# A change to a kernel

A Trainium2 kernel in raw Bass. Each change is traced through the code before it is run; then its result is given, and at the end why.

## The inputs

From the reference program:

~~~python
kernel_name = 'mk_prb_d2_jaxref_r4_50a30c'
~~~

The reference program's inputs, by name, type and shape:

~~~text
L0_attn_x: float32 [1, 4096, 256]
L0_attn_w_qkv: float32 [768, 256]
L0_attn_w_out: float32 [256, 256]
L0_attn_b_out: float32 [256]
L0_attn_proj: float32 [8, 32, 128]
L0_ffn_weight: float32 [256, 256]
L0_ffn_bias: float32 [256]
L1_attn_Wq: float32 [256, 256]
L1_attn_bq: float32 [256]
L1_attn_Wk: float32 [256, 256]
L1_attn_bk: float32 [256]
L1_attn_Wv: float32 [256, 256]
L1_attn_bv: float32 [256]
L1_attn_Wo: float32 [256, 256]
L1_attn_bo: float32 [256]
L1_attn_W1: float32 [256, 1024]
L1_attn_b1: float32 [1024]
L1_attn_W2: float32 [1024, 256]
L1_attn_b2: float32 [256]
L1_attn_g1: float32 [256]
L1_attn_beta1: float32 [256]
L1_attn_g2: float32 [256]
L1_attn_beta2: float32 [256]
L1_ffn_Wfc_s: float32 [256, 1024]
L1_ffn_bfc_s: float32 [1024]
L1_ffn_Wproj_s: float32 [1024, 256]
L1_ffn_bproj_s: float32 [256]
L1_ffn_Wr: float32 [256, 8]
L1_ffn_Wfc: float32 [8, 256, 1024]
L1_ffn_bfc: float32 [8, 1024]
L1_ffn_Wproj: float32 [8, 1024, 256]
L1_ffn_bproj: float32 [8, 256]
~~~

## The kernel

This version passes the check below. Parts that the changes do not touch are left out, as marked.

~~~python
from contextlib import ExitStack
import concourse.bass as bass
from concourse import mybir
f32 = mybir.dt.float32
bf16 = mybir.dt.bfloat16
u32 = mybir.dt.uint32
ALU = mybir.AluOpType
ACT = mybir.ActivationFunctionType
AX = mybir.AxisListType
P = 128
N_TOK = 4096
D = 256
DC = D // P
BLK = 512
NB = N_TOK // BLK
TPB = BLK // P
EPS = 1e-5
H0, HD0, F0 = 8, 32, 128
WIN = 32
QB = 32
FP6_MAX = 7.5
H1, HD1 = 16, 16
HG = 4
NG = H1 // HG
PARTS = 3
# ... lines 26 to 32 stand in the diff
HC = HID // P
NE = 8
def semaphores(nc, ctx, phase, names):
    return {n: ctx.enter_context(nc.semaphore(f"{phase}_{n}")) for n in names.split()}
class Chain:
    def __init__(self, eng, sem):
        self.eng, self.sem, self.base, self.n = eng, sem, 0, 0
    def step(self, ins):
        self.n += 1
        ins.then_inc(self.sem, 1)
        self.eng.wait_ge(self.sem, self.base + self.n)
    def mark(self, ins):
        self.n += 1
        ins.then_inc(self.sem, 1)
def wait_alone(eng, sem, value, spare):
    eng.wait_ge(sem, value)
    eng.sem_inc(spare, 1)
def start_at_one(eng, *sems):
    for s in sems:
        eng.sem_inc(s, 1)
# ... lines 53 to 56 left out
BANKS = 4
FRONT_CHAIN = 58
def front(nc, io, scr):
    with ExitStack() as ctx:
        def sb(name, shape, dt=f32):
            return ctx.enter_context(nc.sbuf_tensor("f_" + name, shape, dt))
        S = semaphores(nc, ctx, "f", "w_load x_load x2_load tab_load consts ident_ok "
                 "chain pchain a_filled a_drained d_filled d_drained "
# ... lines 65 to 87 left out
        X = sb("X", [P, TPB, D])
# ... lines 89 to 99 left out
        QP = sb("QP", [P, H0, 2, BLK])
# ... lines 101 to 110 left out
        parts = sb("parts", [P, PARTS, 4, BLK], bf16)
# ... lines 112 to 127 left out
        D_V, D_WIN, D_ATT, D_OUT, D_GATE, D_QK, D_VA = 0, 2, 10, 14, 16, 18, 26
# ... lines 129 to 131 left out
        def _(sp):
# ... lines 133 to 156 left out
            def rows(t, i):
                return t[bass.ds(i * BLK, BLK), :].rearrange("(t p) c -> p t c", p=P)
            with sp.Fori(0, NB) as i:
                sp.wait_ge(S["xn_ready"], i * TPB + 1)
                sp.dma_start(X[:], rows(io["x"], i)).then_inc(S["x_load"], 16)
# ... lines 162 to 164 left out
                sp.dma_start(tab[:], io["rope"][:, :, bass.ds(i * BLK, BLK)]).then_inc(S["tab_load"], 16)
# ... lines 166 to 169 left out
                sp.dma_start(scr["xn1T"][:, bass.ds(i * BLK, BLK)].rearrange("(c p) n -> p c n", p=P),
                             xn1T[:]).then_inc(S["store_t"], 16)
                sp.wait_ge(S["gates_ready"], i + 1)
                sp.dma_start(scr["gates"][bass.ds(i * BLK, BLK), :].rearrange("(t p) c -> p t c", p=P),
                             gates[:]).then_inc(S["store_g"], 16)
                sp.wait_ge(S["d_drained"], i * D_USES + BANKS + D_USES)
                sp.dma_start(scr["va"][bass.ds(i * BLK, BLK), :].rearrange("(t p) c -> p t c", p=P),
                             va[:].rearrange("p t h e -> p t (h e)")).then_inc(S["store_v"], 16)
                wait_alone(sp, S["lo_ready"], (i + 1) * 4 + 1, S["spare"])
                for n, name in enumerate(("qparts", "kparts")):
                    for r in range(PARTS):
                        sp.dma_start(
                            scr[name][r, :, bass.ds(i * BLK, BLK)].rearrange("(c p) n -> p c n", p=P),
# ... lines 183 to 189 left out
        def _(pool):
            c = Chain(pool, S["pchain"])
            nc.gpsimd.memset(projp[:], 0.0).then_inc(S["consts"], 1)
            c.step(nc.gpsimd.memset(ident[:], 0.0))
            c.step(nc.gpsimd.affine_select(out=ident[:], in_=ident[:], compare_op=ALU.not_equal, fill=1.0,
                                           base=0, pattern=[[-1, P]], channel_multiplier=1))
            c.step(nc.gpsimd.memset(winmask[:], 1.0))
            wv3 = winmask[:].rearrange("p (w e) -> p w e", e=WIN)
            c.step(nc.gpsimd.affine_select(out=wv3, in_=wv3, compare_op=ALU.is_ge, fill=0.0,
                                           base=0, pattern=[[-WIN, P // WIN], [0, WIN]], channel_multiplier=1))
            c.step(nc.gpsimd.affine_select(out=wv3, in_=wv3, compare_op=ALU.is_ge, fill=0.0,
                                           base=WIN - 1, pattern=[[WIN, P // WIN], [0, WIN]], channel_multiplier=-1))
# ... lines 202 to 206 left out
            with pool.Fori(0, NB) as i:
                c.base, c.n = 7 + i * 2, 0
# ... lines 209 to 214 left out
                for m in range(4):
                    pool.wait_ge(S["hi_ready"], i * 4 + m + 1)
                    nc.gpsimd.tensor_tensor(rc[:, m, :], rc[:, m, :], parts[:, 0, m, :], ALU.subtract).then_inc(S["r1_ready"], 1)
                for m in range(4):
                    pool.wait_ge(S["mid_ready"], i * 4 + m + 1)
                    nc.gpsimd.tensor_tensor(parts[:, 2, m, :], rc[:, m, :], parts[:, 1, m, :], ALU.subtract).then_inc(S["lo_ready"], 1)
        @block.scalar
        def _(act):
            act.sem_inc(S["a_drained"], BANKS)
            act.sem_inc(S["feat"], 2)
# ... lines 225 to 227 left out
            with act.Fori(0, NB) as i:
# ... lines 229 to 239 left out
                for u in range(2 * H0):
                    act.wait_ge(S["a_filled"], fil + A_FEAT + u + 1)
                    act.wait_ge(S["feat"], i * 2 * H0 + u + 1)
                    nc.scalar.activation(E[:, u % 2, :], abank(DC + A_FEAT + u), ACT.Exp)
# ... lines 244 to 249 left out
                nc.scalar.activation(gt[1][:], gt[0][:], ACT.Exp).then_inc(S["gate_e_out"], 1)
                for k in range(DC):
                    act.wait_ge(S["a_filled"], fil + A_ZT + k + 1)
                    nc.scalar.activation(zT[:, k, :], abank(DC + A_ZT + k), ACT.Identity,
                                         bias=be1c[:, k:k + 1], scale=g1c[:, k:k + 1]).then_inc(S["a_drained"], 1)
# ... lines 255 to 262 left out
        def _(dve):
            c = Chain(dve, S["chain"])
            V = nc.vector
            dve.sem_inc(S["d_drained"], BANKS)
            def fp6(src, dst, t1, t2, n):
# ... lines 268 to 270 left out
                c.step(V.tensor_reduce(sc[:, 0:g], s3, AX.X, ALU.max, apply_absolute_value=True))
# ... lines 272 to 281 left out
            def norm(src, dst, k, i):
                for t in range(TPB):
                    c.mark(V.bn_stats(st[:, t, :], src[:, t, :]))
                wait_alone(dve, S["chain"], c.base + c.n, S["spare"])
                for t in range(TPB):
                    c.mark(V.bn_aggr(mv[:, t, :], st[:, t, :]))
                dve.wait_ge(S["chain"], c.base + c.n)
# ... lines 289 to 300 left out
            with dve.Fori(0, NB) as i:
                c.base, c.n = pre + i * FRONT_CHAIN, 0
                dfil = i * D_USES
                dve.wait_ge(S["x_load"], 16 * i + 16)
                for ins in norm(X, XN, 0, i):
# ... lines 306 to 318 left out
                for h in range(H0):
                    dve.wait_ge(S["d_filled"], dfil + D_WIN + h + 1)
                    m3 = winmask[:].unsqueeze(1).to_broadcast([P, TPB, P])
                    V.tensor_tensor(SW[:, h, :, :], dbank(D_WIN + h).rearrange("p (t k) -> p t k", t=TPB), m3,
                                    ALU.mult).then_inc(S["d_drained"], 1)
                for k in range(DC):
# ... lines 325 to 327 left out
                    V.tensor_tensor(attT[:, k, :], dbank(D_ATT + 2 * k), rden[:, k, :], ALU.mult).then_inc(S["d_drained"], 2)
# ... lines 329 to 349 left out
                c.step(V.tensor_reduce(g1s[0][:], lg, AX.X, ALU.max))
                V.tensor_tensor(gt[0][:], lg, bcast(g1s[0][:], NE), ALU.subtract).then_inc(S["d_drained"], 2)
                dve.wait_ge(S["gate_e_out"], i + 1)
                c.step(V.tensor_reduce(g1s[0][:], gt[1][:], AX.X, ALU.add))
                c.step(V.reciprocal(g1s[0][:], g1s[0][:]))
                c.step(V.tensor_tensor(gt[1][:], gt[1][:], bcast(g1s[0][:], NE), ALU.mult))
                for k, (src, one) in enumerate(((gt[1], gt[2]), (gt[3], gt[4]))):
                    c.step(V.tensor_reduce(g1s[1][:], src[:], AX.X, ALU.max))
                    c.step(V.tensor_tensor(one[:], src[:], bcast(g1s[1][:], NE), ALU.is_equal))
                    c.step(V.tensor_tensor(one[:], one[:], idxkey[:], ALU.mult))
                    c.step(V.tensor_reduce(g1s[2][:], one[:], AX.X, ALU.max))
                    c.step(V.tensor_tensor(one[:], one[:], bcast(g1s[2][:], NE), ALU.is_equal))
                    if k == 0:
                        c.step(V.scalar_tensor_tensor(gt[3][:], one[:], -2.0, src[:], ALU.mult, ALU.add))
                c.step(V.tensor_tensor(gt[2][:], gt[2][:], gt[4][:], ALU.add))
                c.step(V.tensor_tensor(gt[2][:], gt[2][:], gt[1][:], ALU.mult))
                c.step(V.tensor_reduce(g1s[1][:], gt[2][:], AX.X, ALU.add))
                c.step(V.reciprocal(g1s[1][:], g1s[1][:]))
                dve.wait_ge(S["store_g"], i * 16 + 1)
                V.tensor_tensor(gates[:], gt[2][:], bcast(g1s[1][:], NE), ALU.mult).then_inc(S["gates_ready"], 1)
                dve.wait_ge(S["tab_load"], 16 * i + 16)
                for m in range(4):
                    for s in range(2):
# ... lines 373 to 379 left out
                        V.scalar_tensor_tensor(dst, dbank(u), bqk[:, 2 * m + s:2 * m + s + 1], tab[:, s, :],
                                               ALU.add, ALU.mult).then_inc(S["d_drained"], 1)
# ... lines 382 to 390 left out
        def _(pe):
            T = nc.tensor
            pe.wait_ge(S["ident_ok"], 1)
            pe.wait_ge(S["wq_ready"], 1)
            for k in range(DC):
                pe.wait_ge(S["a_drained"], k + 1)
                for o in range(DC):
                    last = T.transpose(abank(k)[:, o * P:(o + 1) * P], wraw[:, o, k * P:(k + 1) * P], ident[:])
                last.then_inc(S["a_filled"], 1)
            with pe.Fori(0, NB) as i:
                abase, dbase = i * A_USES + DC, i * D_USES
                def transposes(src, use, k):
                    pe.wait_ge(S["a_drained"], abase + use + k + 1)
                    for t in range(TPB):
                        last = T.transpose(abank(DC + use + k)[:, t * P:(t + 1) * P], src[:, t, k * P:(k + 1) * P], ident[:])
                    last.then_inc(S["a_filled"], 1)
# ... lines 407 to 412 left out
                for m in range(2 * DC):
# ... lines 414 to 416 left out
                    for k in range(DC):
                        last = T.matmul(abank(DC + A_QK + m), wqkv[:, k, m * P:(m + 1) * P], xnT[:, k, :],
                                        start=k == 0, stop=k == DC - 1)
                    last.then_inc(S["a_filled"], 1)
                for t in range(TPB):
                    if t % 2 == 0:
                        pe.wait_ge(S["d_drained"], dbase + D_V + t // 2 + 1)
                    for k in range(DC):
                        last = T.matmul(dbank(D_V + t // 2)[:, t % 2 * D:(t % 2 + 1) * D], xnT[:, k, t * P:(t + 1) * P],
                                        wqkv[:, k, 2 * D:3 * D], start=k == 0, stop=k == DC - 1)
                    if t % 2:
                        last.then_inc(S["d_filled"], 1)
                for u in range(2 * H0):
# ... lines 430 to 433 left out
                    T.matmul(abank(DC + A_FEAT + u), projp[:, h, :], qkT[:, DC * s + h // 4, :],
                             start=True, stop=True).then_inc(S["a_filled"], 1)
                for h in range(H0):
                    pe.wait_ge(S["d_drained"], dbase + D_WIN + h + 1)
                    pe.wait_ge(S["feat"], i * 2 * H0 + 2 + 2 * h + 2)
                    for t in range(TPB):
                        last = T.matmul(dbank(D_WIN + h)[:, t * P:(t + 1) * P], QP[:, h, 1, t * P:(t + 1) * P],
                                        QP[:, h, 0, t * P:(t + 1) * P], start=True, stop=True)
                    last.then_inc(S["d_filled"], 1)
                pe.wait_ge(S["d_drained"], dbase + BANKS + D_WIN + H0)
                for k in range(DC):
                    pe.wait_ge(S["d_drained"], dbase + D_ATT + 2 * k + 2)
                    for s in range(2):
                        for t in range(TPB):
                            for j in range(4):
                                h = 4 * k + j
                                lhs = ones32[:] if s else v0[:, t, h * HD0:(h + 1) * HD0]
                                last = T.matmul(dbank(D_ATT + 2 * k + s)[j * HD0:(j + 1) * HD0, t * P:(t + 1) * P],
                                                lhs, SW[:, h, t, :], start=True, stop=True)
                        last.then_inc(S["d_filled"], 1)
                for t in range(TPB):
# ... lines 455 to 458 left out
                    for k in range(DC):
                        T.matmul(dbank(D_OUT + t // 2)[:, t % 2 * D:(t % 2 + 1) * D], attT[:, k, t * P:(t + 1) * P],
                                 wout[:, k, :], start=k == 0, stop=False)
                    for k in range(DC):
                        last = T.matmul(dbank(D_OUT + t // 2)[:, t % 2 * D:(t % 2 + 1) * D], xdT[:, k, t * P:(t + 1) * P],
                                        wdT[:, k, :], start=False, stop=k == DC - 1)
                    if t % 2:
                        last.then_inc(S["d_filled"], 1)
# ... lines 467 to 471 left out
                for t in range(TPB):
                    for k in range(DC):
                        last = T.matmul(dbank(D_GATE)[:, t * NE:(t + 1) * NE], xn1T[:, k, t * P:(t + 1) * P], wr[:, k, :],
                                        start=k == 0, stop=k == DC - 1)
                last.then_inc(S["d_filled"], 2)
# ... lines 477 to 479 left out
                for m in range(4):
                    for s in range(2):
# ... lines 482 to 486 left out
                        for k in range(DC):
                            last = T.matmul(dbank(u), wqk[:, k, w0:w0 + P], zT[:, k, :], start=k == 0, stop=k == DC - 1)
                        last.then_inc(S["d_filled"], 1)
                for t in range(TPB):
                    if t % 2 == 0:
                        pe.wait_ge(S["d_drained"], dbase + D_VA + t // 2 + 1)
                    for k in range(DC):
                        last = T.matmul(dbank(D_VA + t // 2)[:, t % 2 * D:(t % 2 + 1) * D], zT[:, k, t * P:(t + 1) * P],
                                        wv[:, k, :], start=k == 0, stop=k == DC - 1)
                    if t % 2:
                        last.then_inc(S["d_filled"], 1)
def layouts(a):
# ... lines 499 to 501 left out
    col = lambda v: c(v.reshape(-1, P).T)
# ... lines 503 to 509 left out
    return {
        "x": c(a["L0_attn_x"].reshape(N_TOK, D)),
        "wqkvT": c(a["L0_attn_w_qkv"].T), "woutT": c(a["L0_attn_w_out"].T),
# ... lines 513 to 519 left out
        "rope": c(rope), "idxkey": np.tile(np.arange(NE, 0, -1, dtype=np.float32), TPB),
        "Wo": a["L1_attn_Wo"], "bo": a["L1_attn_bo"],
        "W1": a["L1_attn_W1"], "b1c": col(a["L1_attn_b1"]), "W2": a["L1_attn_W2"], "b2": a["L1_attn_b2"],
        "g2c": col(a["L1_attn_g2"]), "be2c": col(a["L1_attn_beta2"]),
        "Wfc_s": a["L1_ffn_Wfc_s"], "bfc_s": col(a["L1_ffn_bfc_s"]),
        "Wproj_s": a["L1_ffn_Wproj_s"], "bproj_s": a["L1_ffn_bproj_s"],
        "Wfc": a["L1_ffn_Wfc"], "bfc": c(a["L1_ffn_bfc"].reshape(NE, HC, P).transpose(2, 0, 1)),
        "Wproj": a["L1_ffn_Wproj"], "bproj": a["L1_ffn_bproj"],
    }
def scratch(nc):
    def dram(name, shape, dt=f32):
        return nc.dram_tensor("scr_" + name, shape, dt).ap()
    return {
        "resid": dram("resid", (N_TOK, D)), "xn1": dram("xn1", (N_TOK, D)), "xn1T": dram("xn1T", (D, N_TOK)),
        "gates": dram("gates", (N_TOK, NE)), "va": dram("va", (N_TOK, H1 * 2 * HD1)),
# ... lines 535 to 543 stand in the diff
            return ctx.enter_context(nc.sbuf_tensor("a_" + name, shape, dt))
# ... lines 545 to 587 stand in the diff
                    rows = slice(HD1 * r, HD1 * (r + 1))
                    heads = slice(G * HG * HD1, (G + 1) * HG * HD1)
                    for b in range(NB):
                        sp.dma_start(QS[j][rows, b * HG * BLK:(b + 1) * HG * BLK].rearrange("e (h n) -> e h n", h=HG),
                                     scr["qparts"][Q_PART[r], heads, b * BLK:(b + 1) * BLK].rearrange(
                                         "(h e) n -> e h n", e=HD1)).then_inc(load[j], 16)
                    sp.dma_start(KS[j][rows, :, :], scr["kparts"][K_PART[r], heads, :].rearrange(
                        "(h e) n -> e h n", e=HD1)).then_inc(load[j], 16)
                w = HG * 2 * HD1
                sp.dma_start(VG[j][:], scr["va"][:, G * w:(G + 1) * w].rearrange(
                    "(k p) c -> p k c", p=P)).then_inc(load[j], 16)
            def store_negmax(n, j, b):
# ... lines 600 to 731 stand in the diff
def tail(nc, io, scr):
    with ExitStack() as ctx:
        acc = ctx.enter_context(nc.sbuf_tensor("t_acc", [P, NB * TPB, D], f32))
        xT = ctx.enter_context(nc.sbuf_tensor("t_xT", [P, DC, N_TOK], f32))
        gates = ctx.enter_context(nc.sbuf_tensor("t_gates", [P, NB * TPB, NE], f32))
        xT_load = ctx.enter_context(nc.semaphore("t_xT_load"))
        feed_forward(nc, io, scr, acc, xT, gates, xT_load)
        experts(nc, io, acc, xT, gates, xT_load)
def feed_forward(nc, io, scr, acc, xT, gates, xT_load):
    with ExitStack() as ctx:
        def sb(name, shape, dt=f32):
            return ctx.enter_context(nc.sbuf_tensor("p_" + name, shape, dt))
        S = semaphores(nc, ctx, "p", "w_load in_load pchain chain ident_ok a_filled a_drained d_filled d_drained "
                 "rstd_in rstd_out z_ready acc_done spare")
        wo = sb("wo", [P, DC, D])
# ... lines 747 to 771 left out
        A_ATT, A_Z, A_H = 0, DC, 2 * DC
# ... lines 773 to 782 left out
        def _(sp):
            start_at_one(sp, S["acc_done"])
            def rows(t, i):
                return t[bass.ds(i * BLK, BLK), :].rearrange("(t p) c -> p t c", p=P)
            for dst, src in weights:
                sp.dma_start(dst, src).then_inc(S["w_load"], 16)
            with sp.Fori(0, NB) as i:
# ... lines 790 to 796 left out
        def _(pool):
            nc.gpsimd.memset(ident[:], 0.0).then_inc(S["pchain"], 1)
            pool.wait_ge(S["pchain"], 1)
            nc.gpsimd.affine_select(out=ident[:], in_=ident[:], compare_op=ALU.not_equal, fill=1.0,
                                    base=0, pattern=[[-1, P]], channel_multiplier=1).then_inc(S["ident_ok"], 1)
            nc.gpsimd.memset(mhalf[:], -0.5).then_inc(S["pchain"], 1)
            pool.wait_ge(S["pchain"], 2)
            with pool.Fori(0, NB) as i:
# ... lines 805 to 807 left out
        def _(act):
            act.sem_inc(S["a_drained"], BANKS)
            act.wait_ge(S["w_load"], 16 * len(weights))
            with act.Fori(0, NB) as i:
# ... lines 812 to 815 left out
                for k in range(DC):
                    act.wait_ge(S["a_filled"], fil + A_Z + k + 1)
                    nc.scalar.activation(zT[:, k, :], abank(A_Z + k), ACT.Identity,
                                         bias=be2c[:, k:k + 1], scale=g2c[:, k:k + 1]).then_inc(S["a_drained"], 1)
# ... lines 820 to 824 left out
        def _(dve):
            V = nc.vector
            c = Chain(dve, S["chain"])
            dve.sem_inc(S["d_drained"], BANKS)
            dve.wait_ge(S["w_load"], 16 * len(weights))
            with dve.Fori(0, NB) as i:
                c.base, c.n = i * FF_CHAIN, 0
# ... lines 832 to 844 left out
                wait_alone(dve, S["chain"], c.base + c.n, S["spare"])
                for t in range(TPB):
                    c.mark(V.bn_aggr(mv[:, t, :], st[:, t, :]))
                dve.wait_ge(S["chain"], c.base + c.n)
                V.tensor_scalar(ve[:], mv[:, :, 1], EPS, None, ALU.add).then_inc(S["rstd_in"], 1)
                dve.wait_ge(S["rstd_out"], i + 1)
                for t in range(TPB):
                    V.tensor_scalar(Y[:, t, :], Y[:, t, :], mv[:, t, 0:1], rstd[:, t:t + 1],
                                    ALU.subtract, ALU.mult).then_inc(S["z_ready"], 1)
                for u in range(2):
                    dve.wait_ge(S["d_filled"], i * FF_D_USES + D_W2 + u + 1)
                    dst = acc[:, bass.ds(i * TPB + 2 * u, 2), :]
# ... lines 857 to 862 left out
        def _(pe):
            T = nc.tensor
            pe.wait_ge(S["ident_ok"], 1)
            pe.wait_ge(S["w_load"], 16 * len(weights))
            with pe.Fori(0, NB) as i:
                abase, dbase = i * FF_A_USES, i * FF_D_USES
                def transposes(src, use, k):
                    pe.wait_ge(S["a_drained"], abase + use + k + 1)
                    for t in range(TPB):
                        last = T.transpose(abank(use + k)[:, t * P:(t + 1) * P], src[:, t, k * P:(k + 1) * P], ident[:])
                    last.then_inc(S["a_filled"], 1)
# ... lines 874 to 877 left out
                for t in range(TPB):
                    if t % 2 == 0:
                        pe.wait_ge(S["d_drained"], dbase + D_WO + t // 2 + 1)
                    for k in range(DC):
                        last = T.matmul(dbank(D_WO + t // 2)[:, t % 2 * D:(t % 2 + 1) * D], attT[:, k, t * P:(t + 1) * P],
                                        wo[:, k, :], start=k == 0, stop=k == DC - 1)
                    if t % 2:
                        last.then_inc(S["d_filled"], 1)
# ... lines 886 to 888 left out
                for m in range(HC):
# ... lines 890 to 892 left out
                    for k in range(DC):
                        last = T.matmul(abank(A_H + m), w1[:, k, m * P:(m + 1) * P], zT[:, k, :],
                                        start=k == 0, stop=k == DC - 1)
                    last.then_inc(S["a_filled"], 1)
                pe.wait_ge(S["a_drained"], abase + BANKS + A_H + HC)
                for t in range(TPB):
                    if t % 2 == 0:
                        pe.wait_ge(S["d_drained"], dbase + D_W2 + t // 2 + 1)
                    for k in range(HC):
                        last = T.matmul(dbank(D_W2 + t // 2)[:, t % 2 * D:(t % 2 + 1) * D], hT[:, k, t * P:(t + 1) * P],
                                        w2[:, k, :], start=k == 0, stop=k == HC - 1)
                    if t % 2:
                        last.then_inc(S["d_filled"], 1)
def experts(nc, io, acc, xT, gates, xT_load):
    with ExitStack() as ctx:
        def sb(name, shape, dt=f32):
            return ctx.enter_context(nc.sbuf_tensor("m_" + name, shape, dt))
        S = semaphores(nc, ctx, "m", "load0 load1 up_done hid_ready down_done down_read acc_done out_store spare")
        load = (S["load0"], S["load1"])
        WF = [sb(f"WF{j}", [P, DC, HID]) for j in range(2)]
        WP = [sb(f"WP{j}", [P, HC, D]) for j in range(2)]
# ... lines 914 to 917 left out
        UP = ctx.enter_context(nc.psum_tensor("m_up", [P, BANKS, BLK], f32))
        DN = ctx.enter_context(nc.psum_tensor("m_dn", [P, BANKS, BLK], f32))
        LOADS = 4
        block = ctx.enter_context(nc.Block())
        @block.sync
        def _(sp):
            start_at_one(sp, S["hid_ready"], S["down_read"], S["acc_done"])
            def fetch(j, wf, wp, bf, bp):
                sp.dma_start(WF[j][:], wf.rearrange("(c p) n -> p c n", p=P)).then_inc(load[j], 16)
                sp.dma_start(WP[j][:], wp.rearrange("(c p) n -> p c n", p=P)).then_inc(load[j], 16)
                sp.dma_start(BF[j][:], bf).then_inc(load[j], 16)
                sp.dma_start(BP[j][:], bp.partition_broadcast(P)).then_inc(load[j], 16)
            def fetch_routed(j, e):
                one = bass.ds(e, 1)
# ... lines 932 to 936 left out
            with sp.Fori(0, NE // 2 - 1) as g:
# ... lines 938 to 945 left out
            with sp.Fori(0, NB) as b:
                sp.wait_ge(S["acc_done"], (NE * NB + b + 1) * TPB + 1)
                sp.dma_start(io["out"][bass.ds(b * BLK, BLK), :].rearrange("(t p) c -> p t c", p=P),
                             acc[:, bass.ds(b * TPB, TPB), :]).then_inc(S["out_store"], 16)
# ... lines 950 to 953 left out
        def _(pe):
            T = nc.tensor
            pe.wait_ge(xT_load, 32)
            def expert(j, e):
                with pe.Fori(0, NB) as b:
                    n = n_of(e, b)
                    def up(m):
# ... lines 961 to 964 left out
                        for k in range(DC):
                            last = T.matmul(UP[:, m % BANKS, :], WF[j][:, k, m * P:(m + 1) * P],
                                            xT[:, k, bass.ds(b * BLK, BLK)], start=k == 0, stop=k == DC - 1)
                        last.then_inc(S["up_done"], 1)
                    def down(m):
                        pe.wait_ge(S["hid_ready"], n * HC + m + 1 + 1)
                        for t in range(TPB):
                            if m == 0:
                                pe.wait_ge(S["down_read"], n * TPB + 1)
                            last = T.matmul(DN[:, t, 0:D], hT[:, m, t * P:(t + 1) * P], WP[j][:, m, :],
                                            start=m == 0, stop=m == HC - 1)
                            if m == HC - 1:
                                last.then_inc(S["down_done"], 1)
# ... lines 978 to 982 left out
            with pe.Fori(0, NE // 2) as g:
                for j in range(2):
                    wait_alone(pe, load[j], (g + 1) * 16 * LOADS, S["spare"])
                    expert(j, 2 * g + j)
            pe.wait_ge(load[0], (NE // 2 + 1) * 16 * LOADS)
            expert(0, NE)
        @block.scalar
        def _(act):
# ... lines 991 to 997 left out
            with act.Fori(0, NE // 2) as g:
                for j in range(2):
                    wait_alone(act, load[j], (g + 1) * 16 * LOADS, S["spare"])
                    expert(j, 2 * g + j)
            act.wait_ge(load[0], (NE // 2 + 1) * 16 * LOADS)
            expert(0, NE)
        @block.vector
        def _(dve):
            V = nc.vector
            dve.wait_ge(xT_load, 32)
            def expert(j, e, routed):
                with dve.Fori(0, NB) as b:
                    n = n_of(e, b)
                    for t in range(TPB):
# ... lines 1012 to 1015 left out
                        if routed:
                            g = gates[:, bass.ds(b * TPB + t, 1), bass.ds(e, 1)].rearrange("p o c -> p (o c)")
                            V.scalar_tensor_tensor(a, tmp[:, t % 2, :], g, a, ALU.mult, ALU.add).then_inc(S["acc_done"], 1)
                        else:
                            V.tensor_tensor(a, tmp[:, t % 2, :], a, ALU.add).then_inc(S["acc_done"], 1)
            with dve.Fori(0, NE // 2) as g:
                for j in range(2):
                    wait_alone(dve, load[j], (g + 1) * 16 * LOADS, S["spare"])
                    expert(j, 2 * g + j, True)
            dve.wait_ge(load[0], (NE // 2 + 1) * 16 * LOADS)
# ... lines 1026 to 1043 left out
~~~

## The check

Each version is built for the chip and then run in the instruction-level simulator with its race detector on. The run must end, and the outputs must be finite and agree with the reference within bounds. A version can fail by a data race, a semaphore race, a deadlock, NaN or inf, wrong values, a read of memory that it has not written, or a refusal by the build. The simulator fills memory that was never written with NaN and refuses most reads of bytes that still belong to an earlier tile.

## Change 1, to the kernel above

~~~diff
--- before.py
+++ after.py
@@ -26,7 +26,6 @@
 Q_PART = (0, 0, 1, 1, 0, 2)
 K_PART = (0, 1, 0, 1, 2, 0)
 ROWS = HD1 * len(Q_PART)
-STACK = ROWS + PARTS
 KT = N_TOK // P
 KB = N_TOK // BLK
 HID = 1024
@@ -535,9 +534,25 @@
         "qparts": dram("qparts", (PARTS, D, N_TOK), bf16), "kparts": dram("kparts", (PARTS, D, N_TOK), bf16),
         "att": dram("att", (N_TOK, D)),
     }
-NM = HG * TPB * KB
-MAX_UNITS = 28
+SHIFTS = 2
+STACK = ROWS + SHIFTS
+CHUNKS = HG * KT
+PERIODS = (CHUNKS + 2) // 3
+GROUPS = 2 * PERIODS - 1
+PAIRS = HG * TPB * KB // 2
+LEAD = 12
+TURN_OUT = 2
+TURN_MAX = 39
+EVENTS = PAIRS + 2
+HEAD_EVENTS = PAIRS + 1 + LEAD
+RING = 12
 SOFT_SCALE = float(HD1) ** -0.5
+def pairs_by(p):
+    return PAIRS * p // PERIODS
+def group_of(chunk):
+    return chunk // 3 * 2 + (chunk % 3 == 2)
+def weigh_at(u):
+    return (HG * u + HG - 1) // 3 + 1
 def attention(nc, io, scr):
     with ExitStack() as ctx:
         def sb(name, shape, dt=f32):
@@ -545,43 +560,46 @@
         def pb(name, shape, dt=f32):
             return ctx.enter_context(nc.psum_tensor("a_" + name, shape, dt))
         S = semaphores(nc, ctx, "a", "load0 load1 ones_ok ident_ok pchain chain qk_done exp_done av_done o_copied "
-                 "chunk_done chunk_max negmax_ready negmaxT_done negmaxT_copied negmax_load outT_done "
+                 "mp_full mp_free negmax_ready negmaxT_copied negmax_load "
                  "normed att_store spare")
         load = (S["load0"], S["load1"])
         LOADS = (NB + 1) * len(Q_PART) + 1
         KS = [sb(f"KS{j}", [STACK, HG, N_TOK], bf16) for j in range(2)]
         QS = [sb(f"QS{j}", [STACK, NB * HG * BLK], bf16) for j in range(2)]
         VG = [sb(f"VG{j}", [P, KT, HG * 2 * HD1]) for j in range(2)]
-        PT = sb("PT", [P, 2, HG, BLK])
-        MX = sb("MX", [P, NM])
+        PT = sb("PT", [P, RING, BLK])
+        MX = sb("MX", [P, PAIRS])
         neg = sb("neg", [P, HG * TPB])
-        negparts = sb("negparts", [P, PARTS, HG * TPB], bf16)
-        negT = sb("negT", [PARTS * HG * TPB, P], bf16)
+        negparts = sb("negparts", [P, SHIFTS, HG * TPB], bf16)
+        negT = sb("negT", [SHIFTS * HG * TPB, P], bf16)
         OS = sb("OS", [P, BLK])
         rd = sb("rd", [P, TPB, HG])
         AO = sb("AO", [P, TPB, HG * HD1])
         identf = sb("identf", [P, P])
         identb = sb("identb", [P, P], bf16)
-        ST = pb("ST", [P, HG, BLK])
-        MP = pb("MP", [P, 2, BLK])
+        STA = pb("STA", [P, 2, BLK])
+        STB = pb("STB", [P, BLK])
+        MP = pb("MP", [P, 2, 2, BLK])
         OT = pb("OT", [P, BLK])
-        TR = pb("TR", [P, BLK])
-        negT_ps = TR[:].bitcast(bf16)[0:PARTS * HG * TPB, 0:P]
+        def negT_ps(slot):
+            return MP[:, slot, 0, :].bitcast(bf16)[0:SHIFTS * HG * TPB, 0:P]
         block = ctx.enter_context(nc.Block())
         @block.gpsimd
         def _(pool):
             for j in range(2):
                 nc.gpsimd.memset(KS[j][ROWS:STACK, :, :], 1.0).then_inc(S["ones_ok"], 1)
                 pool.wait_ge(S["ones_ok"], j + 1)
+            nc.gpsimd.memset(OS[:], 1.0).then_inc(S["pchain"], 1)
             nc.gpsimd.memset(identf[:], 0.0).then_inc(S["pchain"], 1)
-            pool.wait_ge(S["pchain"], 1)
+            pool.wait_ge(S["pchain"], 2)
             nc.gpsimd.affine_select(out=identf[:], in_=identf[:], compare_op=ALU.not_equal, fill=1.0,
                                     base=0, pattern=[[-1, P]], channel_multiplier=1).then_inc(S["pchain"], 1)
-            pool.wait_ge(S["pchain"], 2)
+            pool.wait_ge(S["pchain"], 3)
             nc.gpsimd.tensor_copy(identb[:], identf[:]).then_inc(S["ident_ok"], 1)
         @block.sync
         def _(sp):
-            start_at_one(sp, S["o_copied"], S["normed"], S["av_done"], S["outT_done"], S["att_store"])
+            start_at_one(sp, S["normed"])
+            sp.sem_inc(S["att_store"], 17)
             def load_group(G):
                 j = G % 2
                 for r in range(len(Q_PART)):
@@ -600,132 +618,223 @@
                 sp.wait_ge(S["negmaxT_copied"], n + 1)
                 sp.dma_start(QS[j][ROWS:STACK, bass.ds(b * HG * BLK, HG * BLK)], negT[:]).then_inc(S["negmax_load"], 16)
             def store_out(n, G, b):
-                sp.wait_ge(S["normed"], n + 1 + 1)
+                sp.wait_ge(S["normed"], n + 2 + 1)
                 sp.dma_start(scr["att"][bass.ds(b * BLK, BLK), G * HG * HD1:(G + 1) * HG * HD1].rearrange(
                     "(t p) c -> p t c", p=P), AO[:]).then_inc(S["att_store"], 16)
             load_group(0)
             load_group(1)
             store_negmax(0, 0, 0)
             for G in range(NG):
+                n = G * NB
+                if G:
+                    store_out(n - 1, G - 1, NB - 1)
                 if 1 <= G < NG - 1:
-                    sp.wait_ge(S["av_done"], G * NB * KT + 1)
+                    sp.wait_ge(S["av_done"], (n + 1) * KT)
                     load_group(G + 1)
-                with sp.Fori(0, NB - 1) as b:
-                    store_negmax(G * NB + b + 1, G % 2, b + 1)
-                    store_out(G * NB + b, G, b)
+                store_negmax(n + 1, G % 2, 1)
+                with sp.Fori(1, NB - 1) as b:
+                    store_out(n + b - 1, G, b - 1)
+                    store_negmax(n + b + 1, G % 2, b + 1)
+                store_out(n + NB - 2, G, NB - 2)
                 if G < NG - 1:
-                    store_negmax((G + 1) * NB, 1 - G % 2, 0)
-                store_out(G * NB + NB - 1, G, NB - 1)
-            sp.wait_ge(S["att_store"], NG * NB * 16 + 1)
+                    store_negmax(n + NB, 1 - G % 2, 0)
+            store_out(NG * NB - 1, NG - 1, NB - 1)
+            sp.wait_ge(S["att_store"], NG * NB * 16 + 17)
         @block.tensor
         def _(pe):
             T = nc.tensor
-            def max_chunk(n, j, b, m):
-                h, t, kb = m // (TPB * KB), m // KB % TPB, m % KB
-                pe.wait_ge(S["chunk_max"], n * NM + max(m - 1, 0))
-                T.matmul(MP[:, m % 2, :], QS[j][0:ROWS, bass.ds((b * HG + h) * BLK + t * P, P)],
-                         KS[j][0:ROWS, h, kb * BLK:(kb + 1) * BLK], start=True, stop=True).then_inc(S["chunk_done"], 1)
-            def negmax_transpose(n):
+            def room(e):
+                pe.wait_ge(S["mp_free"], e + 1)
+            def max_pair(e, slot, j, b, x):
+                h, t, kb = x // (TPB * KB // 2), x // (KB // 2) % TPB, x % (KB // 2) * 2
+                room(e)
+                for i in range(2):
+                    last = T.matmul(MP[:, slot, i, :], QS[j][0:ROWS, bass.ds((b * HG + h) * BLK + t * P, P)],
+                                    KS[j][0:ROWS, h, (kb + i) * BLK:(kb + i + 1) * BLK], start=True, stop=True)
+                last.then_inc(S["mp_full"], 1)
+            def negmax_transpose(e, slot, n):
+                room(e)
                 wait_alone(pe, S["negmax_ready"], n + 1, S["spare"])
-                T.transpose(negT_ps, negparts[:].rearrange("p r c -> p (r c)"), identb[:]).then_inc(S["negmaxT_done"], 1)
+                T.transpose(negT_ps(slot), negparts[:].rearrange("p r c -> p (r c)"), identb[:]).then_inc(S["mp_full"], 1)
+            def out_transpose(e, slot, n):
+                room(e)
+                pe.wait_ge(S["o_copied"], n + 1)
+                for t in range(TPB):
+                    last = T.transpose(MP[:, slot, 0, t * P:(t + 1) * P], OS[:, t * P:(t + 1) * P], identf[:])
+                last.then_inc(S["mp_full"], 1)
+            def score(n, j, b, p, wide):
+                for i in range(2 if wide else 1):
+                    c = 3 * p + (i if wide else 2)
+                    u, h = c // HG, c % HG
+                    last = T.matmul(STA[:, i, :] if wide else STB[:], KS[j][:, h, u * P:(u + 1) * P],
+                                    QS[j][:, bass.ds((b * HG + h) * BLK, BLK)], start=True, stop=True)
+                last.then_inc(S["qk_done"], 1)
+            def score_first(n, j, b):
+                pe.wait_ge(S["negmax_load"], 16 * (n + 1))
+                pe.wait_ge(S["exp_done"], n * GROUPS + 2)
+                score(n, j, b, 0, True)
+                score(n, j, b, 0, False)
             def weigh(n, j, u):
-                pe.wait_ge(S["exp_done"], 2 * (n * KT + u + 1))
+                pe.wait_ge(S["exp_done"], n * GROUPS + 2 + group_of(HG * u + HG - 1) + 1)
                 if u == 0:
                     pe.wait_ge(S["o_copied"], n + 1)
                 for h in range(HG):
                     w = slice(h * 2 * HD1, (h + 1) * 2 * HD1)
-                    last = T.matmul(OT[w, :], VG[j][:, u, w], PT[:, u % 2, h, :], start=u == 0, stop=u == KT - 1)
+                    last = T.matmul(OT[w, :], VG[j][:, u, w], PT[:, (HG * u + h) % RING, :], start=u == 0, stop=u == KT - 1)
                 last.then_inc(S["av_done"], 1)
-            def one_block(G, b, ahead):
-                n, j, m = G * NB + b, G % 2, 0
-                pe.wait_ge(S["negmax_load"], 16 * (n + 1))
-                for u in range(KT):
-                    until = min(NM, (u + 1) * NM // MAX_UNITS)
-                    for half in range(2):
-                        if u:
-                            pe.wait_ge(S["exp_done"], 2 * (n * KT + u) - 1 + half)
-                        for h in (2 * half, 2 * half + 1):
-                            last = T.matmul(ST[:, h, :], KS[j][:, h, u * P:(u + 1) * P],
-                                            QS[j][:, bass.ds((b * HG + h) * BLK, BLK)], start=True, stop=True)
-                        last.then_inc(S["qk_done"], 1)
-                        if ahead:
-                            stop = until if half else (m + until) // 2
-                            while m < stop:
-                                max_chunk(n + 1, *ahead, m)
-                                m += 1
-                    if u:
-                        weigh(n, j, u - 1)
-                    if ahead and u == KT - 2:
-                        negmax_transpose(n + 1)
+            def one_block(G, b, next1, next2):
+                n, j, k = G * NB + b, G % 2, 0
+                first = HEAD_EVENTS + n * EVENTS - (0 if next1 else LEAD)
+                done = {weigh_at(u): u for u in range(KT - 1)}
+                for p in range(PERIODS):
+                    if p:
+                        pe.wait_ge(S["exp_done"], n * GROUPS + 2 + 2 * (p - 1) + 1)
+                        score(n, j, b, p, True)
+                    for x in range(pairs_by(p), pairs_by(p + 1)):
+                        if x == pairs_by(p) + 1 and p in done:
+                            weigh(n, j, done[p])
+                        if x < PAIRS - LEAD and next1:
+                            max_pair(first + k, (HEAD_EVENTS + k) % 2, *next1, x + LEAD)
+                            k += 1
+                        if x >= PAIRS - LEAD and next2:
+                            max_pair(first + k, (HEAD_EVENTS + k) % 2, *next2, x - PAIRS + LEAD)
+                            k += 1
+                    if p in done and pairs_by(p + 1) < pairs_by(p) + 2:
+                        weigh(n, j, done[p])
+                    if p == TURN_OUT:
+                        out_transpose(first + k, (HEAD_EVENTS + k) % 2, n)
+                        k += 1
+                    if p == TURN_MAX and next1:
+                        negmax_transpose(first + k, (HEAD_EVENTS + k) % 2, n + 1)
+                        k += 1
+                    if p and p < PERIODS - 1:
+                        pe.wait_ge(S["exp_done"], n * GROUPS + 2 + 2 * (p - 1) + 2)
+                        score(n, j, b, p, False)
+                if next1:
+                    score_first(n + 1, *next1)
                 weigh(n, j, KT - 1)
-                pe.wait_ge(S["o_copied"], n + 1 + 1)
-                pe.wait_ge(S["normed"], n + 1)
-                if ahead:
-                    pe.wait_ge(S["negmaxT_copied"], n + 2)
-                for t in range(TPB):
-                    last = T.transpose(TR[:, t * P:(t + 1) * P], OS[:, t * P:(t + 1) * P], identf[:])
-                last.then_inc(S["outT_done"], 1)
             pe.wait_ge(S["ident_ok"], 1)
             pe.wait_ge(S["ones_ok"], 2)
             pe.wait_ge(load[0], LOADS * 16)
-            for m in range(NM):
-                max_chunk(0, 0, 0, m)
-            negmax_transpose(0)
+            for x in range(PAIRS):
+                max_pair(x, x % 2, 0, 0, x)
+            negmax_transpose(PAIRS, PAIRS % 2, 0)
+            for x in range(LEAD):
+                max_pair(PAIRS + 1 + x, (PAIRS + 1 + x) % 2, 0, 1, x)
+            score_first(0, 0, 0)
             for G in range(NG):
-                with pe.Fori(0, NB - 1) as b:
-                    one_block(G, b, (G % 2, b + 1))
-                if G < NG - 1:
-                    pe.wait_ge(load[1 - G % 2], LOADS * 16 * ((G + 1) // 2 + 1))
-                    one_block(G, NB - 1, (1 - G % 2, 0))
-                else:
-                    one_block(G, NB - 1, None)
+                j, last = G % 2, G == NG - 1
+                with pe.Fori(0, NB - 2) as b:
+                    one_block(G, b, (j, b + 1), (j, b + 2))
+                if not last:
+                    pe.wait_ge(load[1 - j], LOADS * 16 * ((G + 1) // 2 + 1))
+                one_block(G, NB - 2, (j, NB - 1), None if last else (1 - j, 0))
+                one_block(G, NB - 1, None if last else (1 - j, 0), None if last else (1 - j, 1))
+            e = HEAD_EVENTS + (NG * NB - 1) * EVENTS - LEAD + 1
+            out_transpose(e, e % 2, NG * NB)
         @block.scalar
         def _(act):
-            with act.Fori(0, NG * NB) as n:
-                for u in range(KT):
-                    for half in range(2):
-                        act.wait_ge(S["qk_done"], 2 * (n * KT + u) + half + 1)
-                        if half == 0:
-                            act.wait_ge(S["av_done"], n * KT + max(u - 1, 0) + 1)
-                        nc.scalar.activation(PT[:, u % 2, 2 * half:2 * half + 2, :], ST[:, 2 * half:2 * half + 2, :],
-                                             ACT.Exp, scale=SOFT_SCALE).then_inc(S["exp_done"], 1)
-                act.wait_ge(S["av_done"], (n + 1) * KT + 1)
-                act.wait_ge(S["outT_done"], n + 1)
+            act.sem_inc(S["exp_done"], 2)
+            act.sem_inc(S["av_done"], KT)
+            act.sem_inc(S["o_copied"], 1)
+            def exps(n, p, wide):
+                g = 2 * p + (not wide)
+                c = 3 * p + (0 if wide else 2)
+                last = c + (1 if wide else 0)
+                act.wait_ge(S["qk_done"], n * GROUPS + g + 1)
+                if last >= RING:
+                    act.wait_ge(S["av_done"], (n + 1) * KT + (last - RING) // HG + 1)
+                else:
+                    before = max((x + CHUNKS - CHUNKS % RING if x < CHUNKS % RING else x + CHUNKS - CHUNKS % RING - RING) // HG
+                                 for x in range(c, last + 1))
+                    act.wait_ge(S["av_done"], n * KT + before + 1)
+                if wide:
+                    nc.scalar.activation(PT[:, c % RING:c % RING + 2, :], STA[:], ACT.Exp,
+                                         scale=SOFT_SCALE).then_inc(S["exp_done"], 1)
+                else:
+                    nc.scalar.activation(PT[:, c % RING, :], STB[:], ACT.Exp, scale=SOFT_SCALE).then_inc(S["exp_done"], 1)
+            def one_block(n, more):
+                for p in range(1, PERIODS):
+                    exps(n, p, True)
+                    if p < PERIODS - 1:
+                        exps(n, p, False)
+                if more:
+                    exps(n + 1, 0, True)
+                    exps(n + 1, 0, False)
+                act.wait_ge(S["av_done"], (n + 2) * KT)
+                act.wait_ge(S["mp_full"], HEAD_EVENTS + n * EVENTS + (pairs_by(TURN_OUT + 1) if more else -LEAD) + 1)
                 nc.scalar.copy(OS[:], OT[:]).then_inc(S["o_copied"], 1)
+            exps(0, 0, True)
+            exps(0, 0, False)
+            with act.Fori(0, NG * NB - 1) as n:
+                one_block(n, True)
+            one_block(NG * NB - 1, False)
         @block.vector
         def _(dve):
             V = nc.vector
             c = Chain(dve, S["chain"])
-            FIRST, STEPS = 6, 7
-            def maxima(n, base):
-                c.base, c.n = base, 0
-                for m in range(NM):
-                    dve.wait_ge(S["chunk_done"], n * NM + m + 1)
-                    V.reduce_max(MX[:, m:m + 1], MP[:, m % 2, :], AX.X).then_inc(S["chunk_max"], 1)
-                dve.wait_ge(S["chunk_max"], (n + 1) * NM)
-                c.step(V.reduce_max(neg[:], MX[:].rearrange("p (c k) -> p c k", k=KB), AX.X))
-                c.step(V.tensor_scalar(neg[:], neg[:], -1.0, None, ALU.mult))
-                for r in range(PARTS - 1):
-                    c.step(V.tensor_copy(negparts[:, r, :], neg[:]))
-                    c.step(V.tensor_tensor(neg[:], neg[:], negparts[:, r, :], ALU.subtract))
-                V.tensor_copy(negparts[:, PARTS - 1, :], neg[:]).then_inc(S["negmax_ready"], 1)
-                dve.wait_ge(S["negmaxT_done"], n + 1)
-                V.tensor_copy(negT[:], negT_ps).then_inc(S["negmaxT_copied"], 1)
-            def normalise(n):
-                dve.wait_ge(S["outT_done"], n + 1 + 1)
-                o4 = TR[:].rearrange("p (t h e) -> p t h e", t=TPB, h=HG)
+            FIRST, STEPS = 3, 4
+            dve.sem_inc(S["mp_free"], 2)
+            def maximum(e, slot, x):
+                dve.wait_ge(S["mp_full"], e + 1)
+                V.reduce_max(MX[:, x:x + 1], MP[:, slot, :, :].rearrange("p a n -> p (a n)"), AX.X).then_inc(S["mp_free"], 1)
+            def shifts(n, e):
+                dve.wait_ge(S["mp_free"], e + 3)
+                c.step(V.tensor_reduce(neg[:], MX[:].rearrange("p (c k) -> p c k", k=KB // 2), AX.X, ALU.max, negate=True))
+                c.step(V.tensor_copy(negparts[:, 0, :], neg[:]))
+                c.step(V.tensor_tensor(neg[:], neg[:], negparts[:, 0, :], ALU.subtract))
+                V.tensor_copy(negparts[:, 1, :], neg[:]).then_inc(S["negmax_ready"], 1)
+            def spread(n, e, slot, after):
+                dve.wait_ge(S["mp_full"], e + 1)
+                if after:
+                    dve.wait_ge(S["negmax_load"], n * 16)
+                V.tensor_copy(negT[:], negT_ps(slot)).then_inc(S["negmaxT_copied"], 1)
+                dve.wait_ge(S["negmaxT_copied"], n + 1)
+                dve.sem_inc(S["mp_free"], 1)
+            def normalise(n, e, slot):
+                dve.wait_ge(S["mp_full"], e + 1)
+                o4 = MP[:, slot, 0, :].rearrange("p (t h e) -> p t h e", t=TPB, h=HG)
                 c.step(V.reciprocal(rd[:], o4[:, :, :, HD1]))
                 dve.wait_ge(S["att_store"], n * 16 + 1)
                 V.tensor_tensor(AO[:].rearrange("p t (h e) -> p t h e", h=HG), o4[:, :, :, 0:HD1],
                                 bcast(rd[:], HD1), ALU.mult).then_inc(S["normed"], 1)
-            maxima(0, 0)
+                dve.wait_ge(S["normed"], n + 1 + 1)
+                dve.sem_inc(S["mp_free"], 1)
+            def one_block(n, more1, more2):
+                c.base, c.n, k = FIRST + n * STEPS, 0, 0
+                first = HEAD_EVENTS + n * EVENTS - (0 if more1 else LEAD)
+                for p in range(PERIODS):
+                    for x in range(pairs_by(p), pairs_by(p + 1)):
+                        if x < PAIRS - LEAD and more1:
+                            maximum(first + k, (HEAD_EVENTS + k) % 2, x + LEAD)
+                            k += 1
+                            if x == PAIRS - LEAD - 1:
+                                shifts(n + 1, first + k - 1)
+                        if x >= PAIRS - LEAD and more2:
+                            maximum(first + k, (HEAD_EVENTS + k) % 2, x - PAIRS + LEAD)
+                            k += 1
+                    if p == TURN_OUT:
+                        normalise(n, first + k, (HEAD_EVENTS + k) % 2)
+                        k += 1
+                    if p == TURN_MAX and more1:
+                        spread(n + 1, first + k, (HEAD_EVENTS + k) % 2, True)
+                        k += 1
+            for x in range(PAIRS):
+                maximum(x, x % 2, x)
+            shifts(0, PAIRS - 1)
+            spread(0, PAIRS, PAIRS % 2, False)
+            for x in range(LEAD):
+                maximum(PAIRS + 1 + x, (PAIRS + 1 + x) % 2, x)
             assert c.n == FIRST
-            with dve.Fori(0, NG * NB - 1) as n:
-                maxima(n + 1, FIRST + n * STEPS)
-                normalise(n)
+            with dve.Fori(0, NG * NB - 2) as n:
+                one_block(n, True, True)
                 assert c.n == STEPS
-            c.base, c.n = FIRST + (NG * NB - 1) * STEPS, 0
-            normalise(NG * NB - 1)
+            n = NG * NB - 2
+            one_block(n, True, False)
+            one_block(n + 1, False, False)
+            e = HEAD_EVENTS + (n + 1) * EVENTS - LEAD + 1
+            c.base, c.n = FIRST + (n + 1) * STEPS + 1, 0
+            normalise(n + 2, e, e % 2)
 FF_A_USES = 12
 FF_D_USES = 4
 FF_CHAIN = 12
~~~

### Trace

1. Hunks in order.
- `STACK` moves: 98 instead of 99 (`SHIFTS = 2`). New constants: `CHUNKS` 128, `PERIODS` 130//3 = 43, `GROUPS` 85, `PAIRS` 64, `EVENTS` 66, `HEAD_EVENTS` 77, `RING` 12.
- Semaphores: `mp_full`/`mp_free` replace the chunk, `negmaxT_done` and `outT_done` ones. Buffers: `PT` is a 12-slot ring, `MX` is [P,64], `negT` has 32 rows. PSUM: `STA` 2 banks, `STB` 1, `MP` 4, `OT` 1; `TR` is gone.
- Pool: memset of `OS`. Sync: initial counts and store order.
- PE, ACT and DVE: attention loops rewritten, with output transposed one block late.

2. Space and shapes. PSUM is 2+1+4+1 = 8 banks of 2 KiB, exactly the capacity. SBUF: KS and QS 131072 B, VG 32768, PT 24576, the rest about 4.5 KB; near 193000 B against about 212992. `negT` 32x128 = 4096 elements matches `QS[96:98]` by 2048. Row r*16+h*4+t flattens to column h*512+t*128+p, the order the scores read. `MX` index h*16+t*4+pair folds by `KB // 2` = 4 to h*4+t. Closed.

3. Do PE and DVE number events alike? In an ordinary block, 52 pairs for `next1` (x+12), 12 for `next2`, and two transposes give 66. Both sides place the output event after the pairs of p=2 (`pairs_by(3)` = 192//43 = 4, so k=4), and the max transpose after p=39. 66 is even, so slot `(77+k)%2` equals e%2. Block 30 has no `next2`: 54 events. Block 31 starts at 77+31*66-12, which is 77+30*66+54. It has one event, and the last transpose takes the next number. Closed.

4. `MP` reuse. `room(e)` needs mp_free >= e+1, initial 2, so event e-2 is freed. Pair events are freed by `reduce_max` itself; the two transposes by `dve.sem_inc(S["mp_free"], 1)`. Could that sequencer increment run before the read ends? `dve.wait_ge(S["negmaxT_copied"], n + 1)` and `dve.wait_ge(S["normed"], n + 1 + 1)` stand in front. Could it overtake the previous `reduce_max` increment? The copy waited on is behind that reduce in the VectorE queue, which the Trainium skill calls strict FIFO; its completion covers the reduce. This mixture remains the riskiest count, but the lines order it.

5. A `reduce_max` reads two banks at once, [P,1024] contiguous. The Trainium skill's advanced page says one instruction may read multiple PSUM banks. The pair increments on the second matmul; matmuls complete in program order, so both banks are full. The 1024-wide exp over `STA` is the same case.

6. Shift path. x=51 lies in p=34 (`pairs_by(35)` = 52). `shifts` waits mp_free >= e+3, that is, all maxima through e. Its first reduce is chained, so later `next2` writes of MX[0..11] cannot overtake the read. The PE transposes at p=39 after `negmax_ready` n+2. `spread` overwrites `negT` only after `negmax_load` reaches (n+1)*16, the previous DMA finished. Does losing a third bf16 part spoil values? The same rounded shift enters numerator and denominator, so it cancels; with about 16 bits the exponent stays near its maximum. Closed.

7. Chain counts. Prologue: 3 steps = `FIRST`. A block: reciprocal plus 3 = `STEPS`. Block 31 takes one step on base 3+31*4; the final base adds that 1. Closed.

8. Score banks. Period p wide waits exp_done >= n*85+2+2(p-1)+1, the prior wide exp; narrow waits one more. p=42 has no narrow, giving 85 groups. `score_first` waits 85(n+1)+2 for block n+1, all exps of block n. ACT uses the same group numbers, with `exps(n + 1, 0, ...)` last in the block. Closed.

9. Ring. Chunk 12 wants weigh 0: (13-12)//4 = 0. Middle, p=20 wide: chunks 60,61 want (61-12)//4 = 12, slots 0,1 last held chunks 48,49, unit 12. Block wrap: slot 0 last held chunk 120 (unit 30), slot 4 chunk 124 (unit 31), slot 8 chunk 116 (unit 29); the expression gives these. First block: initial av_done 32 satisfies 31+1. Wide starts 0,3,6,9 never wrap. PE reads `(HG * u + h) % RING` after `group_of` of the last chunk: unit 0 needs chunk 3, group 2; unit 31 group 84. Closed.

10. Cycle at block end? PE issues `score_first(n+1)` before weigh 31. It needs exps of block n and the shift DMA, neither of which needs weigh 31: chunk 127 needs unit (127-12)//4 = 28, issued at (4*28+3)//3+1 = p 39. Next, ACT's first exps of block n+1 need unit 30, issued at p=42. Then ACT's copy needs weigh 31, already issued. Only p=1's chunk 4 needs unit 31. PE at p=2 needs exp group 2 and o_copied, both reachable. No cycle.

11. Late output. `o_copied` starts at 1, so block 0 transposes `OS` filled with 1.0 by Pool; PE sees it through pchain and `ident_ok`. That dummy has reciprocal 1, finite, and is not stored: `store_out(n)` waits normed >= n+3, meaning normalise(n+1). ACT rewrites `OS` after mp_full >= 77+66n+5, the output event at k=4; in block 31 the offset is -12+1, k=0. `OT` is restarted only at o_copied >= n+1. `AO`: normalise(2) waits 33 = 17+16, store 0 done; normalise(32) waits 513 = 17+31*16. The final wait 529 counts all 32 stores. Closed.

12. Sync order. In block n the queue waits store n-1 (normalise(n), p=2) and then store_negmax n+1 (p=39): the same order as DVE. At G=1, `av_done >= (8+1)*32` = 288 = 32+8*32: group 0 fully weighed before its buffer is reloaded. PE waits for that load before block 6 of group G, whose `next2` first reads it. Group 0's block 6 waits load[1] once; group 1's waits load[0] twice. Closed.

13. Initial increments: ACT increments `exp_done`, `av_done` and `o_copied` before its first exp, and PE's weighs need exps, so no early count is ambiguous. `normed` thresholds require SP's 1 together with the normalises. `negate=True` on a reduce is not shown elsewhere and the Trainium skill does not say whether the builder accepts it; nothing printed contradicts it.

14. No printed line fails. The riskiest access is reuse of an `MP` slot after a transpose, closed by the completion waits before `dve.sem_inc(S["mp_free"], 1)`; next is the `PT` ring at block wrap, closed by `before`. The forecast is a pass, with doubt left on how the detector treats the mixed increments of `mp_free`.

Verdict before the run: it passes the check (chance of passing: 79 in 100).

### Result

The version passed the check. It also gave the right result on a Trainium2 chip.

## Why change 1 passed

A near version deadlocked:

~~~text
DeadlockException: Deadlock detected!
simulate(): machine quiescent with 5 timeline(s) still parked — deadlock:
  The program has branches, so an instruction said to be still to come may never run.
  Core 0: DVE is stuck at I-11935 (EventSemaphore, just before kernel.py:799): a_chain (Sem139) is 129 and must be >= 132. Everything found on this core that adds to it has run; DVE I-11933 (Reciprocal, kernel.py:797) is the last in program order.
[cut]
~~~

From that version to this one:

~~~diff
--- before.py
+++ after.py
@@ -834,5 +834,5 @@
             one_block(n + 1, False, False)
             e = HEAD_EVENTS + (n + 1) * EVENTS - LEAD + 1
-            c.base, c.n = FIRST + (n + 2) * STEPS, 0
+            c.base, c.n = FIRST + (n + 1) * STEPS + 1, 0
             normalise(n + 2, e, e % 2)
 FF_A_USES = 12
~~~

The place where the near version broke was the hand-written base of the `chain` count before the last `normalise`. `Chain.step` waits for `self.base + self.n`, so the base must equal the increments already made.

Counted from the code: the prologue's `shifts` makes `FIRST` = 3. Blocks 0 to 30 make `STEPS` = 4 each (three in `shifts`, one reciprocal in `normalise`), 124 in all. Block 31, run as `one_block(n + 1, False, False)`, has no `shifts` and makes only 1. The total is 128.

With n = 30, `c.base, c.n = FIRST + (n + 1) * STEPS + 1, 0` gives 3 + 124 + 1 = 128. The last reciprocal raises `chain` to 129 and the wait asks for 129.

The near version's `FIRST + (n + 2) * STEPS` credits block 31 with four steps and gives 131, so the wait asks for 132. Its message shows exactly that: `a_chain` "is 129 and must be >= 132", with the Reciprocal the last instruction that adds to it. Nothing later increments the semaphore, so DVE parks for ever.

The rule comes from the code: a wait target must not exceed the increments its semaphore can receive. The message confirms the numbers.

The trace in hindsight. The forecast was right. Step 7 decided the point that the near version got wrong: it derived the base from "Block 31 takes one step" and matched it to the printed constant. Step 14 ranked `MP` slot reuse and the `PT` ring as riskier.

One sentence is false: step 10's "Only p=1's chunk 4 needs unit 31". By `before`, chunks 4 to 7 reuse the slots of chunks 124 to 127, all of unit 31, so the narrow exp of p=1 and the wide exp of p=2 need it too. The step's conclusion stands, because PE issues weigh 31 before block n+1's p=1.

The result settles two open doubts: step 13's on `negate=True`, which the build accepted, and step 14's on the mixed increments of `mp_free`, which the race detector passed. The right result on the chip was observed separately.

To carry over. When a software-pipelined loop gets shortened last blocks, recount each hand-set semaphore base from the increments those blocks really make, not from the full-block step count, and compare the final wait with the final total.
